# A change to a kernel

A Trainium2 kernel in raw Bass. Each change is traced through the code before it is run; then its result is given, and at the end why.

## The inputs

From the reference program:

~~~python
kernel_name = 'mk_gnn_preln_d4_gnn_r16_3c1c4b'
~~~

The reference program's inputs, by name, type and shape:

~~~text
x: float32 [3125, 128]
src: int32 [100000]
dst: int32 [100000]
edge_type_16: int32 [100000]
edge_weight: float32 [100000]
L0_gnn_W1: float32 [128, 128]
L0_gnn_a_src1: float32 [4, 32]
L0_gnn_a_dst1: float32 [4, 32]
L0_gnn_b1: float32 [128]
L0_gnn_W2: float32 [128, 128]
L0_gnn_a_src2: float32 [4, 32]
L0_gnn_a_dst2: float32 [4, 32]
L0_gnn_b2: float32 [128]
L1_gnn_weights: float32 [4, 128, 128]
L2_gnn_Wself1: float32 [128, 128]
L2_gnn_Wneigh1: float32 [128, 128]
L2_gnn_b1: float32 [128]
L2_gnn_Wself2: float32 [128, 128]
L2_gnn_Wneigh2: float32 [128, 128]
L2_gnn_b2: float32 [128]
L2_gnn_Wself3: float32 [128, 128]
L2_gnn_Wneigh3: float32 [128, 128]
L2_gnn_b3: float32 [128]
L2_gnn_Wskip1: float32 [128, 128]
L2_gnn_Wskip2: float32 [128, 128]
L2_gnn_g1: float32 [128]
L2_gnn_beta1: float32 [128]
L2_gnn_g2: float32 [128]
L2_gnn_beta2: float32 [128]
L2_gnn_g3: float32 [128]
L2_gnn_beta3: float32 [128]
L2_gnn_a1: float32 []
L2_gnn_a2: float32 []
L2_gnn_a3: float32 []
L3_gnn_edge_emb_W: float32 [16, 32]
L3_gnn_msg_W: float32 [128, 160]
L3_gnn_msg_b: float32 [128]
L3_gnn_upd_W: float32 [128, 128]
L3_gnn_upd_b: float32 [128]
L3_gnn_ln_g: float32 [128]
L3_gnn_ln_b: float32 [128]
~~~

## The kernel

This version passes the check below. Parts that the changes do not touch are left out, as marked.

~~~python
from contextlib import ExitStack
import concourse.bass as bass
from concourse import mybir
F32 = mybir.dt.float32
I32 = mybir.dt.int32
ALU = mybir.AluOpType
ACT = mybir.ActivationFunctionType
AX = mybir.AxisListType
N = 3125
D = 128
E = 100000
HEADS = 4
HC = D // HEADS
TYPES = 16
TP = 125
NT = N // TP
CH = 7
# ... lines 18 to 27 stand in the diff
    def __call__(self, ins):
        ins.then_inc(self.sem, 1)
        self.n += 1
        self.eng.wait_ge(self.sem, self.n + self.off)
def sweep(eng, n, body):
    def at(t):
        return (NT * n + t) % 3, (NT * n + t) // 3
    body(0, *at(0))
    with eng.Fori(0, 7) as i:
        for u in range(3):
            slot, turn = at(1 + u)
# ... lines 39 to 56 stand in the diff
                 out):
    with ExitStack() as ctx:
        def sb(name, shape, dt=F32):
            return ctx.enter_context(nc.sbuf_tensor(name, shape, dt))
        sems = {}
        def S(name):
            if name not in sems:
                sems[name] = ctx.enter_context(nc.semaphore(name))
            return sems[name]
        count_d = nc.dram_tensor("edge_count", [N * NP + JUNK, 1], F32).ap()
        weight_d = nc.dram_tensor("edge_weight_sum", [N * NP + JUNK, 1], F32).ap()
        count_m = count_d[0:N * NP, :].rearrange("(n d) o -> n (d o)", d=NP)
        weight_m = weight_d[0:N * NP, :].rearrange("(n d) o -> n (d o)", d=NP)
        table_d = nc.dram_tensor("message_table", [TYPES * N, D], F32).ap()
        agg_d = nc.dram_tensor("message_sum", [N + JUNK, D], F32).ap()
        fm = sb("feature_major", [128, 9 * NP])
        def arr(k):
            return fm[:, k * NP:(k + 1) * NP]
        X, Dinv, H, Sf, Df, P0, P1, P2, P3 = (arr(k) for k in range(9))
        seg = fm[0:TP, 5 * NP:9 * NP].rearrange("p (h n) -> p h n", h=HEADS)
        tiles = sb("tiles", [128, 3 * NP])
        A = [tiles[0:TP, s * NP:(s + 1) * NP] for s in range(3)]
        NM = sb("node_major", [TP, NT, D])
        hs = sb("stationary_tile", [TP, 3, D])
        edges = sb("edges", [TP, 3, EC], I32)
        srcI, dstI, typeI = (edges[:, k, :] for k in range(3))
# ... lines 83 to 92 left out
        def col(name):
            if name not in col_at:
                col_at[name] = len(col_at)
                assert len(col_at) <= 64
            return cols[:, col_at[name]:col_at[name] + 1]
        s8 = sb("s8", [TP, NT * HEADS])
        s2 = sb("s2", [TP, NT * HEADS])
# ... lines 100 to 107 stand in the diff
              for s in range(3)]
# ... lines 109 to 138 stand in the diff
        SIN = [H, Df, Sf]
        NM_ATT, NM_V, NM_S, NM_MSG, NM_LAST = [1, 2], [3, 4, 5], [6, 7, 8], 9, 10
        SEG_ALL = [HEADS * NT * (k + 1) + 3 * HEADS for k in range(2)]
        BIG = ctx.enter_context(nc.psum_tensor("BIG", [128, CH, 512], F32))
        SM = ctx.enter_context(nc.psum_tensor("SM", [128, 512], F32))
# ... lines 144 to 167 left out
        def _(sp):
# ... lines 169 to 171 left out
            for n, a in vec:
                a = a if len(a.shape) == 1 else a.rearrange("h c -> (h c)")
                sp.dma_start(col(n), a.rearrange("(p o) -> p o", o=1)).then_inc(S("params"), 16)
            for n, a in (("a1", a1), ("a2", a2), ("a3", a3)):
                sp.dma_start(col(n), a.rearrange("(o k) -> o k", o=1).to_broadcast([128, 1])).then_inc(S("params"), 16)
            sp.dma_start(msge[:, :], msgW[:, D:D + 32]).then_inc(S("params"), 16)
            sp.dma_start(msgb_row[:, :], msgb.rearrange("(o p) -> o p", o=1)).then_inc(S("params"), 16)
# ... lines 179 to 193 stand in the diff
                        sp.wait_ge(S("seg_step"), t * HEADS + (HEADS * NT * k + HEADS))
                    else:
                        sp.wait_ge(S("tile_free"), t + (NT * (k - 2) + 1))
                    sp.dma_start(A[s], matrix[bass.ds(t * TP, TP), :] if not isinstance(t, int)
                                 else matrix[t * TP:(t + 1) * TP, :]).then_inc(S(f"tile_in{s}"), 16)
                sweep(sp, k, body)
            def attention(layer):
                for q in range(CH):
                    base = 25 * (CH * layer + q)
                    def body(t, s, turn):
                        sp.wait_ge(S("w_made"), t + (base + 1))
# ... lines 205 to 210 stand in the diff
                if layer:
                    sp.wait_ge(S("attended"), 1 * CH)
                stream(count_m, k)
                k += 1
# ... lines 215 to 220 stand in the diff
            for j in range(3):
                stream(count_m, k)
                k += 1
            for j in range(TYPES):
                sp.wait_ge(S("table_made"), j + 1)
# ... lines 226 to 233 left out
        def _(pool):
            o = Order(pool, S("pool_order"))
            o(nc.gpsimd.memset(A[0], 0.0))
            pool.nop().then_inc(S("zero_tile"), 1)
            o(nc.gpsimd.memset(ones_m, 1.0))
            o(nc.gpsimd.memset(mean_m, 1.0 / D))
            for m in (ident, selA, selB, denA, denB, block_m):
                o(nc.gpsimd.memset(m, 0.0))
            o(nc.gpsimd.memset(pick[:, :, :], 0.0))
# ... lines 243 to 256 stand in the diff
                o(nc.gpsimd.memset(pick[HC * h:HC * h + 1, h, :], 1.0))
            for g, (sel, den) in enumerate(((selA, denA), (selB, denB))):
                for e in range(2):
# ... lines 260 to 313 stand in the diff
            pool.wait_ge(S("gather_index"), 1)
            gather(0, 0)
# ... lines 316 to 337 stand in the diff
            pe.nop().then_inc(S("tile_free"), 3)
            pe.nop().then_inc(S("hp_free"), 3)
            def mm(out_ap, lhsT, rhs, start=True, stop=True):
                return nc.tensor.matmul(out_ap, lhsT, rhs, start=start, stop=stop)
            def product(terms, sources_ready, done):
                for sem, v in sources_ready:
                    pe.wait_ge(S(sem), v)
                for b in range(CH):
                    for j, (w, a) in enumerate(terms):
                        last = mm(big[:, b, :], w, a[:, b * CW:(b + 1) * CW], j == 0, j == len(terms) - 1)
# ... lines 348 to 352 left out
            def to_node_major(a, ready):
                for sem, v in ready:
                    pe.wait_ge(S(sem), v)
                for t in range(NT):
                    last = nc.tensor.transpose(bigT[0:TP, t, :], a[:, t * TP:(t + 1) * TP], ident)
                last.then_inc(S("turned"), 1)
            def to_feature_major(ready):
                for sem, v in ready:
                    pe.wait_ge(S(sem), v)
# ... lines 362 to 372 stand in the diff
                    pe.wait_ge(S(f"tile_in{s}"), (turn + 1) * 16)
                    pe.wait_ge(S("hs_ready"), t + (25 * j + 1))
                    first, stop = isinstance(t, int) and t == 0, isinstance(t, int) and t == NT - 1
                    for b in range(CH):
                        last = mm(big[:, b, :], hs[:, s, :], A[s][:, b * CW:(b + 1) * CW], first, stop)
                    last.then_inc(S("tile_free"), 1)
# ... lines 379 to 382 left out
            for layer in range(2):
# ... lines 384 to 386 left out
                product([(W, H if layer == 0 else P1)], [("gat_in", 1) if layer == 0 else ("attended", CH)], "gat_h")
                product([(asel, H)], [("gat_h_copied", layer + 1), ("gat_sel", layer + 1)], "gat_s")
                product([(adel, H)], [("gat_s_copied", layer + 1)], "gat_d")
# ... lines 390 to 410 stand in the diff
                        for b in range(CH):
                            last = mm(big[:, b, :], ones_m[0:TP, :], A[s][:, b * CW:(b + 1) * CW], first, stop)
                        last.then_inc(S("deg_used"), 1)
# ... lines 414 to 443 left out
                    def body(t, s, turn):
                        pe.wait_ge(S("hp_made"), t * 2 + (2 * base + 2))
                        pe.wait_ge(S("w_made"), t + (base + 4))
                        first, stop = isinstance(t, int) and t == 0, isinstance(t, int) and t == NT - 1
                        for h in range(HEADS):
                            g, e = h // 2, h % 2
                            last = mm(BIG[:, g, 0:CW], hp[s][:, g, e * 128:(e + 1) * 128], U[s][:, h, :],
                                      first and e == 0, stop and e == 1)
                        last.then_inc(S("hp_free"), 1)
# ... lines 453 to 482 left out
            for t in range(NT):
                last = mm(bigT[0:TP, t, :], H[:, t * TP:(t + 1) * TP], asel)
            last.then_inc(S("msg_x"), 1)
            pe.wait_ge(S("nm_ready"), NM_MSG)
            for k in range(TYPES):
# ... lines 488 to 510 stand in the diff
            to_node_major(X, [("x_final", 1)])
        @block.scalar
        def _(act):
            o = Order(act, S("act_order"))
            A_ = nc.scalar.activation
# ... lines 516 to 530 left out
                def body(t, s, turn):
                    act.wait_ge(S("tile_free"), t + (NT * j + 1))
                    src_t = NM[:, t, :] if isinstance(t, int) else NM[:, bass.ds(t, 1), :].rearrange("p o n -> p (o n)")
                    A_(hs[:, s, :], src_t, ACT.Copy).then_inc(S("hs_ready"), 1)
# ... lines 535 to 537 left out
            for layer in range(2):
# ... lines 539 to 541 left out
                A_(ch(Sf), big, ACT.Copy).then_inc(S("gat_s_copied"), 1)
                act.wait_ge(S("gat_d"), layer + 1)
                A_(ch(Df), big, ACT.Copy).then_inc(S("gat_d_copied"), 1)
                turned_skip[0] += 1
                copy_nm()
# ... lines 547 to 565 stand in the diff
                    if q >= 2:
                        act.wait_ge(S("u_made"), 25 * HEADS * (CH * layer + q - 1))
                    for k in range(2):
                        for h in range(HEADS):
                            n = ((layer * CH + q) * 2 + k) * HEADS + h
                            act.wait_ge(S("row_made"), n + 1)
                            A_(rows[:, q % 2, k, h, :], BIG[0:TP, 4 + h % 2, 0:CW], ACT.Copy).then_inc(S("row_copied"), 1)
                copy_rows(0)
                for q in range(CH):
                    if q + 1 < CH:
# ... lines 576 to 581 stand in the diff
                            sc = s2[:, c:c + 1] if isinstance(t, int) else s2[:, bass.ds(c, 1)]
                            A_(U[s][:, h, :], U[s][:, h, :], ACT.Exp, bias=sc).then_inc(S("exp_made"), 1)
                    sweep(act, CH * layer + q, body)
                    act.wait_ge(S("hp_free"), base + NT + 3)
                    A_(accs[:, :, :], BIG[:, 0:2, 0:CW], ACT.Copy).then_inc(S("acc_copied"), 1)
                    act.wait_ge(S("att_scaled"), layer * CH + q + 1)
                    A_(P1[:, q * CW:(q + 1) * CW], P1[:, q * CW:(q + 1) * CW], ACT.Relu,
                       bias=col("b1") if layer == 0 else col("b2")).then_inc(S("attended"), 1)
# ... lines 590 to 617 left out
            A_(TR, bigT[0:TP, 0:TYPES, :], ACT.Copy).then_inc(S("table_types_copied"), 1)
            for k in range(TYPES):
                act.wait_ge(S("table_sum"), k + 1)
                if k >= 2:
                    act.wait_ge(S(f"table_out{k % 2}"), 16 * (k // 2))
# ... lines 623 to 645 stand in the diff
        def _(dve):
            v = nc.vector
            o = Order(dve, S("dve_order"))
            dve.nop().then_inc(S("seg_step"), 3 * HEADS)
            dve.nop().then_inc(S("w_made"), 3)
# ... lines 651 to 670 left out
            dve.wait_ge(S("params"), 16 * n_loads)
            dve.wait_ge(S("fm_turned"), 1)
# ... lines 673 to 703 stand in the diff
                o(v.tensor_scalar(adel, block_m, col("ad1" if layer == 0 else "ad2"), None, ALU.mult))
                signal("gat_sel")
                dve.wait_ge(S("turned"), 2 * layer + 1)
                o(v.tensor_copy(s1[:, :].rearrange("p (t h) -> p t h", h=HEADS),
                                bigT[0:TP, 0:NT, :].rearrange("p t (h c) -> p t h c", c=HC)[:, :, :, 0]))
                o(v.tensor_scalar(s8[:, :], s1[:, :], 0.8, None, ALU.mult))
                o(v.tensor_scalar(s2[:, :], s1[:, :], 0.2, None, ALU.mult))
# ... lines 711 to 735 stand in the diff
                    o(v.tensor_scalar(ch(Dinv), big, 1.0, None, ALU.max))
                    signal("deg_read")
                    o(v.reciprocal(Dinv, Dinv))
# ... lines 739 to 749 stand in the diff
                o(v.tensor_tensor(P0, P0, Df, ALU.add))
                o(v.scalar_tensor_tensor(P0, P0, 0.2, P0, ALU.mult, ALU.max))
                o(v.tensor_tensor(P1, Df, P0, ALU.subtract))
# ... lines 753 to 759 left out
                for q in range(CH):
                    n = CH * layer + q
                    base = NT * n
                    def logits(t, s):
                        dve.wait_ge(S("hp_free"), t + (base + 1))
                        for h in range(HEADS):
                            c = t * HEADS + h
                            sc = s8[:, c:c + 1] if isinstance(t, int) else s8[:, bass.ds(c, 1)]
                            v.scalar_tensor_tensor(U[s][:, h, :], rows[:, q % 2, 0, h, :], sc, rows[:, q % 2, 1, h, :],
                                                   ALU.add, ALU.max).then_inc(S("u_made"), 1)
                    def body(t, s, turn):
                        if not (isinstance(t, int) and t == NT - 1):
# ... lines 772 to 779 stand in the diff
                    cut = slice(q * CW, (q + 1) * CW)
                    dve.wait_ge(S("att_placed"), n + 1)
                    o(v.tensor_tensor(P2[:, cut], P3[:, cut], H[:, cut], ALU.mult))
# ... lines 783 to 816 left out
            for j in range(3):
# ... lines 818 to 831 left out
                o(v.tensor_scalar(P3, P2, 0.0, col(f"a{j + 1}"), ALU.min, ALU.mult))
                o(v.scalar_tensor_tensor((Sf, Df, P2)[j], P2, 0.0, P3, ALU.max, ALU.add))
                signal("sage_prev")
# ... lines 835 to 843 stand in the diff
            dve.wait_ge(S("table_types_copied"), 1)
            for k in range(TYPES):
                if k >= 2:
# ... lines 847 to 853 stand in the diff
            signal("agg_scaled")
            dve.wait_ge(S("upd_out"), 1)
            o(v.scalar_tensor_tensor(ch(P1), big, col("updb"), ch(H), ALU.add, ALU.add))
# ... lines 857 to 884 left out
~~~

## The check

Each version is built for the chip and then run in the instruction-level simulator with its race detector on. The run must end, and the outputs must be finite and agree with the reference within bounds. A version can fail by a data race, a semaphore race, a deadlock, NaN or inf, wrong values, a read of memory that it has not written, or a refusal by the build. The simulator fills memory that was never written with NaN and refuses most reads of bytes that still belong to an earlier tile.

## Change 1, to the kernel above

~~~diff
--- before.py
+++ after.py
@@ -18,10 +18,11 @@
 CW = 448
 NP = CH * CW
 EC = E // TP
-NPAIR = EC // 2
-JUNK = 2 * TP
-ABSENT = -1e30
-assert TP * NT == N and NP >= N and EC % 4 == 0 and NT == 1 + 3 * 7 + 3
+G = 4
+STEPS = EC // G
+JUNK = G * TP
+ABSENT = 1e30
+assert TP * NT == N and NP >= N and STEPS * G == EC and STEPS % 2 == 0 and NT == 1 + 3 * 7 + 3
 class Order:
     def __init__(self, eng, sem):
         self.eng, self.sem, self.n, self.off = eng, sem, 0, 0
@@ -39,18 +40,20 @@
             body(i * 3 + (1 + u), slot, i + turn)
     for t in range(22, NT):
         body(t, *at(t))
-def pairs(eng, body, order=None, steps=0):
+def steps(eng, body, order=None, ordered=0):
     body(0, 0, True)
     body(1, 1, True)
     start = order.n if order else 0
-    with eng.Fori(1, NPAIR // 2) as i:
+    with eng.Fori(1, STEPS // 2) as i:
         for u in range(2):
             if order:
-                order.off = (i - 1) * (2 * steps)
+                order.off = (i - 1) * (2 * ordered)
             body(i * 2 + u, u, False)
     if order:
-        assert order.n == start + 2 * steps
-        order.n, order.off = start + 2 * steps * (NPAIR // 2 - 1), 0
+        assert order.n == start + 2 * ordered
+        order.n, order.off = start + 2 * ordered * (STEPS // 2 - 1), 0
+def group(i):
+    return slice(G * i, G * i + G) if isinstance(i, int) else bass.ds(i * G, G)
 def graph_layers(nc, x, src, dst, etype, eweight, W1, as1, ad1, b1, W2, as2, ad2, b2, LW,
                  Wself1, Wneigh1, sb1, Wself2, Wneigh2, sb2, Wself3, Wneigh3, sb3, Wskip1, Wskip2,
                  g1, beta1, g2, beta2, g3, beta3, a1, a2, a3, embW, msgW, msgb, updW, updb, lng, lnb,
@@ -100,8 +103,9 @@
         s1 = sb("s1", [TP, NT * HEADS])
         smax = sb("smax", [TP, NT, HEADS])
         ident, mean_m, ones_m, block_m = mat("ident"), mat("mean"), mat("ones"), mat("block")
-        junk_i = sb("junk_i", [TP, 4], I32)
-        junk_f = sb("junk_f", [TP, 4])
+        zeros = sb("zeros", [TP, 512])[:, :]
+        junk_i = sb("junk_i", [TP, 2 * G], I32)
+        junk_f = sb("junk_f", [TP, 2 * G])
         U = [tiles[0:TP, s * 1792:(s + 1) * 1792].rearrange("p (h n) -> p h n", h=HEADS) for s in range(3)]
         B = [tiles[0:TP, 5376 + s * CW:5376 + (s + 1) * CW] for s in range(3)]
         hp = [tiles[0:TP, 6720 + s * 512:6720 + (s + 1) * 512].rearrange("p (g n) -> p g n", g=2)
@@ -109,30 +113,30 @@
         smaxD = tiles[0:TP, 0:NT * D]
         accs = tiles[:, 8256:8256 + 2 * CW].rearrange("p (g n) -> p g n", g=2)
         rows = fm[0:TP, 3 * NP:3 * NP + 4 * 1792].rearrange("p (s k h n) -> p s k h n", s=2, k=2, h=HEADS)
-        e0 = 5 * NP
-        keyF = fm[0:TP, e0:e0 + EC]
-        junkD = fm[0:TP, e0 + EC:e0 + 2 * EC]
-        wF = fm[0:TP, e0 + 2 * EC:e0 + 3 * EC]
-        e1 = e0 + 3 * EC
-        eq = fm[0:TP, e1:e1 + 1000].rearrange("p (s a n) -> p s a n", s=2, a=2)
-        eqo = fm[0:TP, e1 + 1000:e1 + 1250]
-        msg = fm[0:TP, e1 + 1280:e1 + 1280 + 512].rearrange("p (s a n) -> p s a n", s=2, a=2)
-        summed = fm[0:TP, e1 + 1792:e1 + 1792 + 512].rearrange("p (s a n) -> p s a n", s=2, a=2)
-        gidx = fm[0:TP, e1 + 2304:e1 + 2304 + EC + 4].bitcast(I32)
-        keyW = fm[0:TP, e1 + 3112:e1 + 3112 + EC]
-        junkW = fm[0:TP, e1 + 3912:e1 + 3912 + EC]
-        earlier = sb("earlier", [TP, 2, 2 * TP])
-        ks = sb("key_slot", [TP, 2, 2])
-        ws = sb("value_slot", [TP, 2, 2, 2])
-        vs = sb("sum_slot", [TP, 2, 2, 2])
-        dup = sb("repeats", [TP, 2, 2])
-        jk = sb("junk_step", [TP, 2, 2])
-        idx = sb("target", [TP, 2, 2], I32)
-        jkw = sb("junk_step_w", [TP, 2, 2])
-        idxw = sb("target_w", [TP, 2, 2], I32)
-        gs = sb("gather_index", [TP, 2, 2], I32)
+        e0, ecp = 5 * NP, EC + 2 * G
+        keyF, junkD, wF, keyW, junkW = (fm[0:TP, e0 + k * ecp:e0 + (k + 1) * ecp] for k in range(5))
+        gidx = wF.bitcast(I32)
+        e1 = e0 + 5 * ecp
+        eq = fm[0:TP, e1:e1 + 4000].rearrange("p (s b n) -> p s b n", s=2, b=G)
+        eq_diagonal = [fm[0:TP, e1 + 2000 * s:e1 + 2000 * s + 2500].rearrange("p (b n) -> p b n", n=(G + 1) * TP)[:, :, 0:TP]
+                       for s in range(2)]
+        eqd = fm[0:TP, e1 + 4500:e1 + 5500].rearrange("p (s b n) -> p s b n", s=2, b=G)
+        assert e1 + 5500 <= 9 * NP
+        later = sb("later", [TP, TP])
+        ks = sb("key_slot", [TP, 2, G])
+        ws = sb("value_slot", [TP, 2, G, 2])
+        vs = sb("count_slot", [TP, 2, G])
+        jk = sb("junk_step", [TP, 2, G])
+        idx = sb("target", [TP, 2, G], I32)
+        gs = sb("gather_index", [TP, 2, G], I32)
+        wsum = sb("weight_sums", [TP, EC])
+        widx = sb("weight_targets", [TP, EC], I32)
+        wvs = sb("weight_slot", [TP, 2, G])
+        wis = sb("weight_target_slot", [TP, 2, G], I32)
         TR = fm[0:TP, 3 * NP:3 * NP + TYPES * D].rearrange("p (k n) -> p k n", k=TYPES)
         tab = [tiles[0:TP, s * NT * D:(s + 1) * NT * D].rearrange("p (t n) -> p t n", t=NT) for s in range(2)]
+        msg, summed = (tiles[0:TP, s * 1024:(s + 1) * 1024].rearrange("p (s b n) -> p s b n", s=2, b=G)
+                       for s in (0, 1))
         LN = [(X, Sf, Df, Df), (X, P2, P3, P3), (X, P2, P3, P3), (P1, P2, P3, P3), (P1, P2, P3, P3),
               (P1, P2, P3, P3), (X, P2, P3, P3), (P1, P2, P3, P3)]
         V = [H, Sf, Df, P0]
@@ -179,15 +183,14 @@
             sp.dma_start(emb[:, :], embW).then_inc(S("params"), 16)
             for k, a in enumerate((src, dst, etype)):
                 sp.dma_start(edges[:, k, :], a.rearrange("(p c) -> p c", p=TP)).then_inc(S("params"), 16)
-            sp.dma_start(wF, eweight.rearrange("(p c) -> p c", p=TP)).then_inc(S("weights_loaded"), 16)
+            sp.dma_start(wF[:, 0:EC], eweight.rearrange("(p c) -> p c", p=TP)).then_inc(S("weights_loaded"), 16)
             sp.wait_ge(S("zero_tile"), 1)
-            with sp.Fori(0, NT) as t:
-                sp.dma_start(count_m[bass.ds(t * TP, TP), :], A[0]).then_inc(S("cleared"), 16)
-                sp.dma_start(weight_m[bass.ds(t * TP, TP), :], A[0]).then_inc(S("cleared"), 16)
-            for m in (count_d, weight_d):
-                sp.dma_start(m[N * NP:, :].rearrange("(p o) n -> p (o n)", p=TP), A[0][:, 0:2]).then_inc(S("cleared"), 16)
+            for m, flat, sem in ((count_m, count_d, "count_cleared"), (weight_m, weight_d, "weight_cleared")):
+                with sp.Fori(0, NT) as t:
+                    sp.dma_start(m[bass.ds(t * TP, TP), :], A[0]).then_inc(S(sem), 16)
+                sp.dma_start(flat[N * NP:, :].rearrange("(p o) n -> p (o n)", p=TP), A[0][:, 0:G]).then_inc(S(sem), 16)
             for k in range(0, (N + JUNK) // TP):
-                sp.dma_start(agg_d[k * TP:(k + 1) * TP, :], A[0][:, 0:D]).then_inc(S("cleared"), 16)
+                sp.dma_start(agg_d[k * TP:(k + 1) * TP, :], A[0][:, 0:D]).then_inc(S("sums_cleared"), 16)
             def stream(matrix, k):
                 def body(t, s, turn):
                     if k < 2:
@@ -205,6 +208,8 @@
                         rows_t = bass.ds(t * TP, TP) if not isinstance(t, int) else slice(t * TP, (t + 1) * TP)
                         sp.dma_start(B[s], count_m[rows_t, q * CW:(q + 1) * CW]).then_inc(S(f"block_in{s}"), 16)
                     sweep(sp, CH * layer + q, body)
+            sp.wait_ge(S("weight_cleared"), 16 * (NT + 1))
+            sp.wait_ge(S("sums_cleared"), 16 * ((N + JUNK) // TP))
             sp.wait_ge(S("count_done"), 1)
             k = 0
             for layer in range(2):
@@ -215,6 +220,7 @@
                 sp.wait_ge(S("seg_step"), SEG_ALL[layer])
                 attention(layer)
             sp.wait_ge(S("attended"), 2 * CH)
+            sp.wait_ge(S("weights_added"), 16 * EC)
             for j in range(3):
                 stream(weight_m, k)
                 k += 1
@@ -243,14 +249,13 @@
             o(nc.gpsimd.memset(X[:, N:NP], 0.0))
             o(nc.gpsimd.memset(ws[:, :, :, :], 1.0))
             o(nc.gpsimd.memset(col("eps5"), 1e-5))
-            o(nc.gpsimd.memset(earlier[:, :, :], 1.0))
-            o(nc.gpsimd.memset(earlier[:, 0, TP:2 * TP], 0.0))
+            o(nc.gpsimd.memset(col("absent"), ABSENT))
+            o(nc.gpsimd.memset(zeros, 0.0))
+            o(nc.gpsimd.memset(later[:, :], 1.0))
             o(nc.gpsimd.affine_select(out=ident, in_=ident, compare_op=ALU.not_equal, fill=1.0,
                                       base=0, pattern=[[-1, 128]], channel_multiplier=1))
-            for a in range(2):
-                cut = earlier[:, a, a * TP:(a + 1) * TP]
-                o(nc.gpsimd.affine_select(out=cut, in_=cut, compare_op=ALU.is_gt, fill=0.0, base=0,
-                                          pattern=[[-1, TP]], channel_multiplier=1))
+            o(nc.gpsimd.affine_select(out=later[:, :], in_=later[:, :], compare_op=ALU.is_gt, fill=0.0, base=0,
+                                      pattern=[[1, TP]], channel_multiplier=-1))
             for h in range(HEADS):
                 r = slice(HC * h, HC * (h + 1))
                 o(nc.gpsimd.memset(block_m[r, r], 1.0))
@@ -260,54 +265,42 @@
                     f = slice(64 * g + HC * e, 64 * g + HC * e + HC)
                     o(nc.gpsimd.tensor_copy(sel[64 * e:64 * e + HC, f], ident[64 * e:64 * e + HC, 64 * e:64 * e + HC]))
                     o(nc.gpsimd.memset(den[64 * e + HC:64 * e + HC + 1, f], 1.0))
-            o(nc.gpsimd.iota(junk_i[:, 0:2], pattern=[[TP, 2]], base=N * NP, channel_multiplier=1))
-            o(nc.gpsimd.iota(junk_i[:, 2:4], pattern=[[TP, 2]], base=N, channel_multiplier=1))
+            o(nc.gpsimd.iota(junk_i[:, 0:G], pattern=[[TP, G]], base=N * NP, channel_multiplier=1))
+            o(nc.gpsimd.iota(junk_i[:, G:2 * G], pattern=[[TP, G]], base=N, channel_multiplier=1))
             pool.nop().then_inc(S("consts_made"), 1)
-            pool.wait_ge(S("cleared"), 16 * (2 * NT + 2 + (N + JUNK) // TP))
+            pool.wait_ge(S("count_cleared"), 16 * (NT + 1))
             def scatter(i, s, first):
                 pool.wait_ge(S("edge_index"), i + 1)
                 pool.wait_ge(S("edge_sums"), i + 1)
-                for m, to, c, sem in ((weight_d, idxw, 0, "weights_added"), (count_d, idx, 1, "counts_added")):
-                    if not (first and s == 0):
-                        pool.wait_ge(S(sem), i * 32)
-                    pool.nop(nofuse=True)
-                    for a in range(2):
-                        nc.gpsimd.indirect_dma_start(
-                            out=m, out_offset=bass.IndirectOffsetOnAxis(ap=to[:, s, a:a + 1], axis=0),
-                            in_=vs[:, s, a, c:c + 1], in_offset=None, bounds_check=N * NP + JUNK - 1,
-                            compute_op=ALU.add).then_inc(S(sem), 16)
-            pairs(pool, scatter)
-            pool.wait_ge(S("counts_added"), 32 * NPAIR)
-            pool.wait_ge(S("weights_added"), 32 * NPAIR)
+                if not (first and s == 0):
+                    pool.wait_ge(S("counts_added"), i * (16 * G))
+                pool.nop(nofuse=True)
+                for a in range(G):
+                    nc.gpsimd.indirect_dma_start(
+                        out=count_d, out_offset=bass.IndirectOffsetOnAxis(ap=idx[:, s, a:a + 1], axis=0),
+                        in_=vs[:, s, a:a + 1], in_offset=None, bounds_check=N * NP + JUNK - 1,
+                        compute_op=ALU.add).then_inc(S("counts_added"), 16)
+            steps(pool, scatter)
+            pool.wait_ge(S("counts_added"), 16 * EC)
             pool.nop().then_inc(S("count_done"), 1)
-            for layer in range(2):
-                def body(t, s, turn):
-                    pool.wait_ge(S(f"tile_in{s}"), (turn + 1) * 16)
-                    if layer == 0:
-                        pool.wait_ge(S("deg_used"), t + 1)
-                    pool.nop(nofuse=True)
-                    nc.gpsimd.tensor_scalar(A[s], A[s], 0.5, ABSENT, ALU.is_lt, ALU.mult).then_inc(S("mask_made"), 1)
-                sweep(pool, layer, body)
-                pool.wait_ge(S("seg_step"), SEG_ALL[layer])
-                for s in range(3):
-                    o(nc.gpsimd.memset(hp[s], 0.0))
-                    for e in range(2):
-                        o(nc.gpsimd.memset(hp[s][:, :, 192 * e + HC:192 * e + HC + 1], 1.0))
-                pool.wait_ge(S("nm_ready"), NM_ATT[layer])
-                for q in range(CH):
-                    base = 25 * (CH * layer + q)
-                    def body(t, s, turn):
-                        pool.wait_ge(S("hp_free"), t + (base + 1))
-                        pool.nop(nofuse=True)
-                        t_nm = NM[:, t, :] if isinstance(t, int) else NM[:, bass.ds(t, 1), :].rearrange("p o n -> p (o n)")
-                        v = t_nm.rearrange("p (g e n) -> p g e n", g=2, e=2)
-                        for e in range(2):
-                            nc.gpsimd.tensor_copy(hp[s][:, :, 192 * e:192 * e + HC], v[:, :, e, :]).then_inc(S("hp_made"), 1)
-                    sweep(pool, CH * layer + q, body)
+            pool.wait_ge(S("weight_cleared"), 16 * (NT + 1))
+            def scatter_weights(i, s, first):
+                o(nc.gpsimd.tensor_copy(wvs[:, s, :], wsum[:, group(i)]))
+                o(nc.gpsimd.tensor_copy(wis[:, s, :], widx[:, group(i)]))
+                if not (first and s == 0):
+                    pool.wait_ge(S("weights_added"), i * (16 * G))
+                pool.nop(nofuse=True)
+                for a in range(G):
+                    nc.gpsimd.indirect_dma_start(
+                        out=weight_d, out_offset=bass.IndirectOffsetOnAxis(ap=wis[:, s, a:a + 1], axis=0),
+                        in_=wvs[:, s, a:a + 1], in_offset=None, bounds_check=N * NP + JUNK - 1,
+                        compute_op=ALU.add).then_inc(S("weights_added"), 16)
+            steps(pool, scatter_weights, o, 2)
+            pool.wait_ge(S("sums_cleared"), 16 * ((N + JUNK) // TP))
             pool.wait_ge(S("table_out0"), 16 * (TYPES // 2))
             pool.wait_ge(S("table_out1"), 16 * (TYPES // 2))
             def gather(i, s):
-                for a in range(2):
+                for a in range(G):
                     nc.gpsimd.indirect_dma_start(
                         out=msg[:, s, a, :], out_offset=None, in_=table_d,
                         in_offset=bass.IndirectOffsetOnAxis(ap=gs[:, s, a:a + 1], axis=0)).then_inc(S(f"gathered{s}"), 16)
@@ -316,22 +309,22 @@
             def messages(i, s, first):
                 pool.wait_ge(S("gather_index"), i + 2)
                 if not (first and s == 0):
-                    pool.wait_ge(S("msg_used"), i)
+                    pool.wait_ge(S("msg_summed"), i)
                 pool.nop(nofuse=True)
                 gather(i + 1, 1 - s)
                 pool.wait_ge(S("msg_index"), i + 1)
                 pool.wait_ge(S("msg_sums"), i + 1)
                 if not (first and s == 0):
-                    pool.wait_ge(S("messages_added"), i * 32)
+                    pool.wait_ge(S("messages_added"), i * (16 * G))
                 pool.nop(nofuse=True)
-                for a in range(2):
+                for a in range(G):
                     nc.gpsimd.indirect_dma_start(
                         out=agg_d, out_offset=bass.IndirectOffsetOnAxis(ap=idx[:, s, a:a + 1], axis=0),
                         in_=summed[:, s, a, :], in_offset=None, bounds_check=N + JUNK - 1,
                         compute_op=ALU.add).then_inc(S("messages_added"), 16)
-            pairs(pool, messages)
-            pool.wait_ge(S("messages_added"), 32 * NPAIR)
-            pool.wait_ge(S("gathered0"), 32 * (NPAIR // 2 + 1))
+            steps(pool, messages)
+            pool.wait_ge(S("messages_added"), 16 * EC)
+            pool.wait_ge(S("gathered0"), 16 * G * (STEPS // 2 + 1))
             pool.nop().then_inc(S("messages_done"), 1)
         @block.tensor
         def _(pe):
@@ -362,11 +355,26 @@
                 for t in range(NT):
                     last = nc.tensor.transpose(BIG[:, t // 4, (t % 4) * TP:(t % 4 + 1) * TP], NM[:, t, :], ident[0:TP, 0:TP])
                 last.then_inc(S("fm_turned"), 1)
-            def keys_to_rows(s):
-                for a in range(2):
-                    last = nc.tensor.transpose(SM[0:TP, a * TP:(a + 1) * TP],
+            def key_rows(i, s, loaded, done):
+                pe.wait_ge(S(loaded), i + 1)
+                for a in range(G):
+                    last = nc.tensor.transpose(BIG[0:TP, s, a * TP:(a + 1) * TP],
                                                ks[:, s, a:a + 1].to_broadcast([TP, TP]), ident[0:TP, 0:TP])
-                return last
+                last.then_inc(S(done), 1)
+            def edge_sums(i, s, first, eq_done, read, value, width, done):
+                pe.wait_ge(S(eq_done), i * (G + 1) + (G + 1))
+                if not first:
+                    for sem in read:
+                        pe.wait_ge(S(sem), i - 1)
+                for a in range(G):
+                    for b in range(G):
+                        mm(BIG[0:TP, 2 + s, a * width:(a + 1) * width], eq[:, s, b, a * TP:(a + 1) * TP], value(s, b),
+                           b == 0, b == G - 1)
+                for a in range(G):
+                    for b in range(a):
+                        mm(BIG[0:TP, 4 + s, a:a + 1], eq[:, s, b, a * TP:(a + 1) * TP], ones_m[0:TP, 0:1], b == 0, False)
+                    last = mm(BIG[0:TP, 4 + s, a:a + 1], eqd[:, s, a, :], ones_m[0:TP, 0:1], a == 0, True)
+                last.then_inc(S(done), 1)
             def aggregate(j):
                 k = 2 + j
                 def body(t, s, turn):
@@ -390,21 +398,16 @@
                 to_node_major(Sf, [("gat_d_copied", layer + 1)])
                 to_node_major(H, [("s_cols", layer + 1)])
                 if layer == 0:
+                    pe.wait_ge(S("nm_ready"), NM_ATT[0])
+                    key_rows(0, 0, "edge_slot", "edge_rows")
                     def build(i, s, first):
-                        pe.wait_ge(S("edge_slot"), i * 2 + 2)
-                        if not (first and s == 0):
-                            pe.wait_ge(S("edge_eq"), i * 2)
-                        keys_to_rows(s).then_inc(S("key_rows"), 1)
-                        pe.wait_ge(S("edge_eq"), i * 2 + 2)
-                        if not (first and s == 0):
-                            pe.wait_ge(S("edge_sums"), i)
-                        for a in range(2):
-                            for b in range(2):
-                                last = mm(SM[0:TP, 256 + 2 * a:258 + 2 * a], eq[:, s, b, a * TP:(a + 1) * TP],
-                                          ws[:, s, b, :], b == 0, b == 1)
-                        last.then_inc(S("edge_summed"), 1)
-                    pairs(pe, build)
-                    pe.wait_ge(S("nm_ready"), NM_ATT[0])
+                        key_rows(i + 1, 1 - s, "edge_slot", "edge_rows")
+                        edge_sums(i, s, first, "edge_eq", ("edge_sums", "edge_index"), lambda s, b: ws[:, s, b, :],
+                                  2, "edge_summed")
+                    steps(pe, build)
+                    pe.wait_ge(S("edge_index"), STEPS)
+                    pe.wait_ge(S("edge_sums"), STEPS)
+                    pe.wait_ge(S("edge_eq"), (G + 1) * (STEPS + 1))
                     def degree(t, s, turn):
                         pe.wait_ge(S(f"tile_in{s}"), (turn + 1) * 16)
                         first, stop = isinstance(t, int) and t == 0, isinstance(t, int) and t == NT - 1
@@ -488,23 +491,17 @@
                 mm(bigT[0:TP, k, :], embT[:, k:k + 1].to_broadcast([32, TP]), weT[:, :], True, False)
                 last = mm(bigT[0:TP, k, :], ones_m[0:1, 0:TP], msgb_row[:, :], False, True)
             last.then_inc(S("msg_t"), 1)
+            pe.wait_ge(S("table_types_copied"), 1)
+            key_rows(0, 0, "msg_slot", "msg_rows")
             def messages(i, s, first):
-                pe.wait_ge(S("msg_slot"), i + 1)
-                if not (first and s == 0):
-                    pe.wait_ge(S("msg_eq"), i * 2)
-                keys_to_rows(s).then_inc(S("dst_rows"), 1)
-                pe.wait_ge(S("msg_eq"), i * 2 + 2)
-                pe.wait_ge(S(f"gathered{s}"), i * 16 + (32 - 16 * s))
-                if not (first and s == 0):
-                    pe.wait_ge(S("msg_sums"), i)
-                for a in range(2):
-                    for b in range(2):
-                        last = mm(BIG[0:TP, 0, a * 128:(a + 1) * 128], eq[:, s, b, a * TP:(a + 1) * TP], msg[:, s, b, :],
-                                  b == 0, b == 1)
-                last.then_inc(S("msg_used"), 1)
-            pe.wait_ge(S("table_types_copied"), 1)
-            pairs(pe, messages)
-            pe.wait_ge(S("msg_sums"), NPAIR)
+                key_rows(i + 1, 1 - s, "msg_slot", "msg_rows")
+                pe.wait_ge(S(f"gathered{s}"), i * (8 * G) + (16 * G - 8 * G * s))
+                edge_sums(i, s, first, "msg_eq", ("msg_sums", "msg_index"), lambda s, b: msg[:, s, b, :],
+                          D, "msg_summed")
+            steps(pe, messages)
+            pe.wait_ge(S("msg_sums"), STEPS)
+            pe.wait_ge(S("msg_index"), STEPS)
+            pe.wait_ge(S("msg_eq"), (G + 1) * (STEPS + 1))
             to_feature_major([("agg_loaded", 16)])
             product([(adel, P0)], [("agg_scaled", 1)], "upd_out")
             layer_norm(7)
@@ -547,19 +544,34 @@
                 if layer == 0:
                     act.wait_ge(S("weights_loaded"), 16)
                     act.wait_ge(S("keys_made"), 1)
+                    def load(i, s):
+                        A_(ws[:, s, :, 0], wF[:, group(i)], ACT.Copy).then_inc(S("edge_value"), 1)
+                        act.wait_ge(S("edge_value"), i + 1)
+                        A_(ks[:, s, :], keyF[:, group(i)], ACT.Copy).then_inc(S("edge_slot"), 1)
+                    load(0, 0)
+                    load(1, 1)
                     def build(i, s, first):
-                        if not first:
-                            act.wait_ge(S("edge_index"), i - 1)
-                            act.wait_ge(S("edge_summed"), i - 1)
-                        at = slice(2 * i, 2 * i + 2) if isinstance(i, int) else bass.ds(i * 2, 2)
-                        A_(ks[:, s, :], keyF[:, at], ACT.Copy).then_inc(S("edge_slot"), 1)
-                        A_(ws[:, s, :, 0], wF[:, at], ACT.Copy).then_inc(S("edge_slot"), 1)
                         act.wait_ge(S("edge_summed"), i + 1)
                         if not first:
-                            act.wait_ge(S("counts_added"), i * 32 - 32)
-                            act.wait_ge(S("weights_added"), i * 32 - 32)
-                        A_(vs[:, s, :, :], SM[0:TP, 256:260].rearrange("p (a c) -> p a c", a=2), ACT.Copy).then_inc(S("edge_sums"), 1)
-                    pairs(act, build)
+                            act.wait_ge(S("counts_added"), i * (16 * G) - 16 * G)
+                        sums = BIG[0:TP, 2 + s, 0:2 * G].rearrange("p (a c) -> p a c", c=2)
+                        A_(wsum[:, group(i)], sums[:, :, 0], ACT.Copy).then_inc(S("weight_sum"), 1)
+                        act.wait_ge(S("weight_sum"), i + 1)
+                        A_(vs[:, s, :], sums[:, :, 1], ACT.Copy).then_inc(S("edge_sums"), 1)
+                        act.wait_ge(S("edge_index"), i + 1)
+                        load(i + 2, s)
+                    steps(act, build)
+                def mask(t, s, turn):
+                    act.wait_ge(S(f"tile_in{s}"), (turn + 1) * 16)
+                    if layer == 0:
+                        act.wait_ge(S("deg_used"), t + 1)
+                    A_(A[s], A[s], ACT.Relu, bias=col("absent")[0:TP, :], scale=-ABSENT).then_inc(S("mask_made"), 1)
+                sweep(act, layer, mask)
+                act.wait_ge(S("seg_step"), SEG_ALL[layer])
+                for s in range(3):
+                    o(A_(hp[s], zeros.rearrange("p (g n) -> p g n", g=2), ACT.Copy))
+                    for e in range(2):
+                        o(A_(hp[s][:, :, 192 * e + HC:192 * e + HC + 1], ones_m[0:TP, 0:2].unsqueeze(2), ACT.Copy))
                 act.wait_ge(S("self_logit"), layer + 1)
                 A_(P3, P3, ACT.Exp).then_inc(S("self_weight"), 1)
                 def copy_rows(q):
@@ -576,6 +588,11 @@
                         copy_rows(q + 1)
                     base = 25 * (CH * layer + q)
                     def body(t, s, turn):
+                        act.wait_ge(S("hp_free"), t + (base + 1))
+                        t_nm = NM[:, t, :] if isinstance(t, int) else NM[:, bass.ds(t, 1), :].rearrange("p o n -> p (o n)")
+                        heads = t_nm.rearrange("p (g e n) -> p g e n", g=2, e=2)
+                        for e in range(2):
+                            A_(hp[s][:, :, 192 * e:192 * e + HC], heads[:, :, e, :], ACT.Copy).then_inc(S("hp_made"), 1)
                         for h in range(HEADS):
                             act.wait_ge(S("u_made"), t * HEADS + (HEADS * base + h + 1))
                             c = t * HEADS + h
@@ -623,23 +640,23 @@
                 A_(tab[k % 2], tab[k % 2], ACT.Relu).then_inc(S("table_made"), 1)
             act.wait_ge(S("dst_made"), 1)
             def index_slot(i, s):
-                at = slice(2 * i, 2 * i + 2) if isinstance(i, int) else bass.ds(i * 2, 2)
-                A_(gs[:, s, :], gidx[:, at], ACT.Copy).then_inc(S("gather_index"), 1)
+                A_(gs[:, s, :], gidx[:, group(i)], ACT.Copy).then_inc(S("gather_index"), 1)
             index_slot(0, 0)
             index_slot(1, 1)
+            def load_key(i, s):
+                A_(ks[:, s, :], keyF[:, group(i)], ACT.Copy).then_inc(S("msg_slot"), 1)
+            load_key(0, 0)
+            load_key(1, 1)
             def messages(i, s, first):
+                act.wait_ge(S(f"gathered{s}"), i * (8 * G) + (16 * G - 8 * G * s))
+                index_slot(i + 2, s)
+                act.wait_ge(S("msg_summed"), i + 1)
                 if not first:
-                    act.wait_ge(S("msg_index"), i - 1)
-                at = slice(2 * i, 2 * i + 2) if isinstance(i, int) else bass.ds(i * 2, 2)
-                A_(ks[:, s, :], keyF[:, at], ACT.Copy).then_inc(S("msg_slot"), 1)
-                act.wait_ge(S(f"gathered{s}"), i * 16 + (32 - 16 * s))
-                index_slot(i + 2, s)
-                act.wait_ge(S("msg_used"), i + 1)
-                if not first:
-                    act.wait_ge(S("messages_added"), i * 32 - 32)
-                A_(summed[:, s, :, :], BIG[0:TP, 0, 0:2 * D].rearrange("p (a n) -> p a n", a=2),
-                   ACT.Copy).then_inc(S("msg_sums"), 1)
-            pairs(act, messages)
+                    act.wait_ge(S("messages_added"), i * (16 * G) - 16 * G)
+                A_(summed[:, s, :, :], BIG[0:TP, 2 + s, :].rearrange("p (a n) -> p a n", a=G), ACT.Copy).then_inc(S("msg_sums"), 1)
+                act.wait_ge(S("msg_index"), i + 1)
+                load_key(i + 2, s)
+            steps(act, messages)
             layer_norm(7)
             copy_nm()
         @block.vector
@@ -673,31 +690,33 @@
             from_turned(None, X, None)
             layer_norm(0, H)
             signal("gat_in")
-            def edge_steps(rows, used, index_ready, eq_done, writers, weights=False):
+            def edge_steps(rows, summed_up, index_ready, eq_done, written, weights):
+                def equal(i, s, reused):
+                    dve.wait_ge(S(rows), i + 1)
+                    if reused:
+                        dve.wait_ge(S(summed_up), i - 1)
+                    for b in range(G):
+                        v.tensor_scalar(eq[:, s, b, :], BIG[0:TP, s, 0:G * TP], ks[:, s, b:b + 1], None,
+                                        ALU.is_equal).then_inc(S(eq_done), 1)
+                    dve.wait_ge(S(eq_done), i * (G + 1) + G)
+                    v.tensor_tensor(eqd[:, s, :, :], eq_diagonal[s], later[:, :].unsqueeze(1).to_broadcast([TP, G, TP]),
+                                    ALU.mult).then_inc(S(eq_done), 1)
                 def body(i, s, first):
-                    dve.wait_ge(S(rows), i + 1)
+                    equal(i + 1, 1 - s, not (first and s == 0))
+                    dve.wait_ge(S(summed_up), i + 1)
+                    repeats = BIG[0:TP, 4 + s, 0:G]
+                    o(v.scalar_tensor_tensor(jk[:, s, :], repeats, 1.0, junkD[:, group(i)], ALU.min, ALU.mult))
+                    if weights:
+                        o(v.scalar_tensor_tensor(junkW[:, group(i)], repeats, 1.0, junkW[:, group(i)], ALU.min, ALU.mult))
+                        o(v.tensor_tensor(widx[:, group(i)], junkW[:, group(i)], keyW[:, group(i)], ALU.add))
                     if not first:
-                        dve.wait_ge(S(used), i - 1)
-                    for a in range(2):
-                        v.tensor_scalar(eq[:, s, a, :], SM[0:TP, 0:2 * TP], ks[:, s, a:a + 1], None,
-                                        ALU.is_equal).then_inc(S(eq_done), 1)
-                    dve.wait_ge(S(eq_done), i * 2 + 2)
-                    at = slice(2 * i, 2 * i + 2) if isinstance(i, int) else bass.ds(i * 2, 2)
-                    for a in range(2):
-                        o(v.tensor_tensor_reduce(eqo, eq[:, s, a, :], earlier[:, a, :], 1.0, 0.0, ALU.mult, ALU.add,
-                                                 dup[:, s, a:a + 1]))
-                    o(v.scalar_tensor_tensor(jk[:, s, :], dup[:, s, :], 1.0, junkD[:, at], ALU.min, ALU.mult))
-                    if not first:
-                        for w in writers:
-                            dve.wait_ge(S(w), i * 32 - 32)
-                    if weights:
-                        o(v.scalar_tensor_tensor(jkw[:, s, :], dup[:, s, :], 1.0, junkW[:, at], ALU.min, ALU.mult))
-                        o(v.tensor_tensor(idxw[:, s, :], jkw[:, s, :], keyW[:, at], ALU.add))
+                        dve.wait_ge(S(written), i * (16 * G) - 16 * G)
                     v.tensor_tensor(idx[:, s, :], jk[:, s, :], ks[:, s, :], ALU.add).then_inc(S(index_ready), 1)
-                pairs(dve, body, o, 5 if weights else 3)
+                equal(0, 0, False)
+                steps(dve, body, o, 3 if weights else 1)
             def junk_steps(at, junk=junkD, key=keyF):
-                for a in range(2):
-                    cut = slice(a, EC, 2)
+                for a in range(G):
+                    cut = slice(a, EC, G)
                     o(v.tensor_scalar(junk[:, cut], key[:, cut], -1.0, junk_f[:, at + a:at + a + 1], ALU.mult, ALU.add))
             for layer in range(2):
                 o(v.tensor_scalar(asel, block_m, col("as1" if layer == 0 else "as2"), None, ALU.mult))
@@ -711,25 +730,28 @@
                 signal("s_cols")
                 if layer == 0:
                     o(v.tensor_copy(junk_f[:, :], junk_i[:, :]))
-                    o(v.tensor_copy(keyF, dstI))
-                    o(v.scalar_tensor_tensor(keyF, srcI, float(NP), keyF, ALU.mult, ALU.add))
+                    dve.wait_ge(S("weights_loaded"), 16)
+                    for a in (keyF, wF):
+                        o(v.memset(a[:, EC:], 0.0))
+                    o(v.tensor_copy(keyF[:, 0:EC], dstI))
+                    o(v.scalar_tensor_tensor(keyF[:, 0:EC], srcI, float(NP), keyF[:, 0:EC], ALU.mult, ALU.add))
                     junk_steps(0)
-                    o(v.tensor_copy(keyW, srcI))
-                    o(v.scalar_tensor_tensor(keyW, dstI, float(NP), keyW, ALU.mult, ALU.add))
+                    o(v.tensor_copy(keyW[:, 0:EC], srcI))
+                    o(v.scalar_tensor_tensor(keyW[:, 0:EC], dstI, float(NP), keyW[:, 0:EC], ALU.mult, ALU.add))
                     junk_steps(0, junkW, keyW)
                     signal("keys_made")
-                    edge_steps("key_rows", "edge_summed", "edge_index", "edge_eq", ("weights_added", "counts_added"), True)
+                    edge_steps("edge_rows", "edge_summed", "edge_index", "edge_eq", "counts_added", True)
                     dve.wait_ge(S("count_done"), 1)
                 def body(t, s, turn):
                     dve.wait_ge(S("mask_made"), t + (NT * layer + 1))
                     for h in range(HEADS):
                         if isinstance(t, int) and t == 0:
-                            v.tensor_scalar(seg[:, h, :], A[s], s1[:, h:h + 1], None, ALU.add).then_inc(S("seg_step"), 1)
+                            v.tensor_scalar(seg[:, h, :], A[s], s1[:, h:h + 1], None, ALU.subtract).then_inc(S("seg_step"), 1)
                             continue
                         c = t * HEADS + h
                         sc = s1[:, c:c + 1] if isinstance(t, int) else s1[:, bass.ds(c, 1)]
                         dve.wait_ge(S("seg_step"), t * HEADS + (HEADS * NT * layer + h + 1 - HEADS + 3 * HEADS))
-                        v.scalar_tensor_tensor(seg[:, h, :], A[s], sc, seg[:, h, :], ALU.add, ALU.max).then_inc(S("seg_step"), 1)
+                        v.scalar_tensor_tensor(seg[:, h, :], A[s], sc, seg[:, h, :], ALU.subtract, ALU.min).then_inc(S("seg_step"), 1)
                 sweep(dve, layer, body)
                 if layer == 0:
                     dve.wait_ge(S("deg_used"), NT)
@@ -739,11 +761,11 @@
                 for t in range(NT):
                     dve.wait_ge(S("seg_turned"), NT * layer + t + 1)
                     v.tensor_reduce(smax[:, t, :], BIG[0:TP, t % CH, 0:HEADS * TP].rearrange("p (h n) -> p h n", h=HEADS),
-                                    AX.X, ALU.max).then_inc(S("smax_made"), 1)
+                                    AX.X, ALU.min).then_inc(S("smax_made"), 1)
                 dve.wait_ge(S("smax_made"), NT * (layer + 1))
-                v.tensor_copy(smaxD.rearrange("p (n c) -> p n c", c=HC),
-                              smax[:, :, :].rearrange("p t h -> p (t h)").unsqueeze(2).to_broadcast([TP, NT * HEADS, HC])
-                              ).then_inc(S("smax_spread"), 1)
+                v.tensor_scalar(smaxD.rearrange("p (n c) -> p n c", c=HC),
+                                smax[:, :, :].rearrange("p t h -> p (t h)").unsqueeze(2).to_broadcast([TP, NT * HEADS, HC]),
+                                -1.0, None, ALU.mult).then_inc(S("smax_spread"), 1)
                 dve.wait_ge(S("smax_turned"), layer + 1)
                 from_turned(ALU.max, P0, Sf)
                 o(v.tensor_copy(P0[:, N:NP], Sf[:, N:NP]))
@@ -772,8 +794,8 @@
                             logits(t + 1, (s + 1) % 3)
                         dve.wait_ge(S("exp_made"), t * HEADS + (HEADS * base + HEADS))
                         dve.wait_ge(S(f"block_in{s}"), (turn + 1) * 16)
-                        v.tensor_tensor(U[s], U[s], B[s].unsqueeze(1).to_broadcast([TP, HEADS, CW]),
-                                        ALU.mult).then_inc(S("w_made"), 1)
+                        v.scalar_tensor_tensor(U[s], U[s], 1.0, B[s].unsqueeze(1).to_broadcast([TP, HEADS, CW]),
+                                               ALU.min, ALU.mult).then_inc(S("w_made"), 1)
                     dve.wait_ge(S("row_copied"), 2 * HEADS * (n + 1))
                     logits(0, base % 3)
                     sweep(dve, n, body)
@@ -835,9 +857,10 @@
             o(v.tensor_tensor(X, X, P2, ALU.add))
             layer_norm(6, H)
             signal("h3_ready")
-            o(v.tensor_copy(keyF, dstI))
-            junk_steps(2)
-            o(v.memset(gidx[:, EC:EC + 4], 0))
+            o(v.tensor_copy(keyF[:, 0:EC], dstI))
+            o(v.memset(keyF[:, EC:], 0.0))
+            junk_steps(G)
+            o(v.memset(gidx[:, EC:], 0))
             o(v.scalar_tensor_tensor(gidx[:, 0:EC], typeI, float(N), srcI, ALU.mult, ALU.add))
             signal("dst_made")
             dve.wait_ge(S("nm_ready"), NM_MSG)
@@ -847,7 +870,7 @@
                     dve.wait_ge(S(f"table_out{k % 2}"), 16 * (k // 2))
                 v.tensor_tensor(tab[k % 2], NM[:, :, :], TR[:, k, :].unsqueeze(1).to_broadcast([TP, NT, D]),
                                 ALU.add).then_inc(S("table_sum"), 1)
-            edge_steps("dst_rows", "msg_used", "msg_index", "msg_eq", ("messages_added",))
+            edge_steps("msg_rows", "msg_summed", "msg_index", "msg_eq", "messages_added", False)
             dve.wait_ge(S("fm_turned"), 2)
             from_turned(ALU.mult, P0, Dinv)
             o(v.memset(P0[:, N:NP], 0.0))
~~~

### Trace

1. The diff, hunk by hunk.
 - Constants: G=4, STEPS=200, JUNK=500, ABSENT=+1e30. `pairs` becomes `steps`; `group(i)` added.
 - Buffers: `zeros`, `later`, `wsum`, `widx`, `wvs`, `wis` new. keyF, junkD, wF, keyW, junkW, eq, eqd re-laid in `fm`. msg and summed move to `tiles`.
 - SP: `cleared` split in three; `weights_added` awaited before the weight streams.
 - Pool: four scatters per step, a separate `scatter_weights`, gathers of four; mask and hp work removed.
 - PE: `key_rows`, one step ahead, and `edge_sums` in BIG banks 0 to 5.
 - ACT: `load`, wsum/vs copies, mask, hp fill and copy, `load_key`.
 - DVE: `equal` one step ahead; min in place of max; a clamp at 1.0; padded key memsets.

2. Layout. e0=15680 and ecp=808, so keyF is 15680..16488, wF 17296..18104, and e1=19720. eq ends at 23720, eqd spans 24220..25220, and 9*NP=28224. The diagonal stride is 625=500+125, so block b starts at b*500+b*125, which is right for both slots. `group(201)` is 804:808, inside 808, and `memset(a[:, EC:], 0.0)` fills it for keyF and wF. SBUF grows by about 8 KiB; hidden allocations prevent an exact total.

3. Are repeats counted properly? `later` keeps 1 where j-p>0. Bank 4+s column a sums equality over b<a plus p<j within a, so only the first occurrence keeps its key and the others go to distinct junk rows (125*4=500). Keys stay below 9.81M, under 2^24. The group sums over all b are complete. Values close.

4. Edge pipeline, first trips. ACT runs load(0) and load(1). PE issues key_rows(0), key_rows(1), then waits edge_eq 5. DVE runs equal(0), equal(1), then waits edge_summed 1. ACT copies sums, waits edge_index 1 and runs load(2); PE key_rows(2) waits edge_slot 3. `written` is awaited only from i=2 at 64, which scatter(0) supplies. No cycle appears.

5. Bank reuse. key_rows(i+1) rewrites the bank read by equal(i-1); PE had waited edge_eq (i-1)*5+5 before. edge_sums(i) rewrites banks 2+s and 4+s after edge_sums and edge_index reach i-1, meaning step i-2 is evacuated. eq slot reuse waits `summed_up` i. Parallel readers use different banks: ACT 2+s, DVE 4+s and 0/1. Closed by those waits.

6. Last build trip, i=199. key_rows(200) and equal(200) run beyond the work; PE waits edge_eq 5*201=1005 before degree writes. ACT load(201) reads keyF and wF padding after its last edge_sums increment. Does seg, written by DVE over these bytes, race with it? ACT's own `mask` follows on that FIFO engine, and DVE waits `mask_made` before seg. That closes this stage.

7. Order counts. Three ordered ops per edge step with weights, one without, two in `scatter_weights`; `steps` asserts agree. wvs slot s is rewritten at step i after step i-1 awaited (i-1)*64, so step i-2's DMAs are finished. wsum and widx were awaited through edge_sums and edge_index. Clears are awaited at 16*26.

8. Mask. Relu(-1e30*a+1e30) gives 1e30 for a=0 and 0 for integer a>=1. A-s1 with min, then times -1, reproduces the maximum. Clamping U at 1.0 before the product leaves valid edges essentially unchanged and stops an inf times zero.

9. hp on ACT. Copies wait hp_free t+base+1, with 3 initial credits, so they need PE step t-3 only; its w_made needs an earlier exp. No cycle. hp's initial fill waits SEG_ALL, after all A use. `zeros` and `absent` are memset before consts_made, which the key preparation precedes. The removed nm_ready wait concerned NM, which ACT itself writes; in layer 0 the build chain passes through nm_ready on PE, and the `o` fills follow copy_nm on ACT's FIFO.

10. Message stage, first trips. index_slot(0), index_slot(1), load_key(0), load_key(1) are unconditional. The gathered thresholds are 64, 64, 128, matching slots. msg and summed overlay tab, but pool waits table_out0 and table_out1 at 128 before the first gather. gathered0 totals 16*4*101, agreeing with the final wait.

11. Last message trip, i=199. ACT runs the gathered wait, index_slot(201), waits msg_summed 200, writes summed with msg_sums, then `act.wait_ge(S("msg_index"), i + 1)` and `load_key(i + 2, s)`. That last line reads keyF[:, 804:808], columns 16484..16488 of fm, and raises msg_slot to 202. The question is who awaits it.

12. The largest msg_slot wait is PE's key_rows(200), needing 201. msg_eq 1005, msg_sums 200 and msg_index 200 all can be met before load_key(201) runs; msg_sums precedes it on ACT.

13. Next writer of those bytes: P0 is columns 15680..18816. Directly after edge_steps, DVE does `dve.wait_ge(S("fm_turned"), 2)` and `from_turned(ALU.mult, P0, Dinv)`, whose destination, by its use before, is P0. Columns 804..808 of P0 are exactly the padding that load_key(201) reads.

14. Trace fm_turned 2 backward: PE to_feature_major, agg_loaded, SP's load, then pool's messages_done, which rests on messages_added and gathered0. Those rest on ACT only through msg_sums 200 and gather_index, both earlier in ACT's queue than load_key(201). PE's waits before the transposes add nothing later from ACT. The hidden SP lines 226 to 233 and from_turned's body could hold another wait, but no printed line suggests one on msg_slot.

15. Could step 6's closure apply here? There ACT's mask followed and DVE awaited it. Here ACT's next work is layer_norm(7), which follows DVE's P1 update, itself after the P0 write. So no ACT event after load_key(201) reaches DVE first. index_slot(201) by contrast precedes msg_sums(199) on a FIFO engine and is covered.

16. Weighing: values, pipelines and space hold as far as printed. The one opening is the trailing prefetch read of keyF in the message stage against DVE's write of P0. In time the read would usually finish long before, so the values should survive, but nothing orders the pair, and a race detector judges by ordering. The forecast is a data race.

Verdict before the run: it fails with a data race (chance of passing: 29 in 100).

### Result

The version failed with a data race.

~~~text
RaceCondition: Single-core race (core 0)
WRITE(feature_major) without proper synchronization with prior op READ(feature_major) which is Activation instruction #3928, but this WRITE is only synchronized with Activation instructions through #3927.
Prior Instruction I-9408 : ACT Activation out=[dt.float32@key_slot_set+4:[[8, 125], [1, 4]]] in=[dt.float32@feature_major_set:R[Activation_tmp_9406][[28224, 125], [1, 4]], 0, 1, 0] func=ActivationFunctionType.Copy  update:S[msg_slot]++1
Current Instruction I-13005 : DVE TensorTensor wait:S[fm_turned]>=2 out=[dt.float32@feature_major_set+15680:[[28224, 128], [1, 3000]]] in=[dt.float32@BIG_set:[[3584, 128], [512, 6], [1, 500]], dt.float32@feature_major_set+3136:[[28224, 128], [1, 3000]]] op=AluOpType.mult  update:S[dve_order]++1
~~~

## Trying a fix

Steps 11 to 15 found this fault. Activation #3928 is `load_key(201)`, raising `msg_slot` to 202; the DVE write from column 15680 is `from_turned(ALU.mult, P0, Dinv)`, whose `fm_turned` wait orders it only through #3927. DVE must also await all `STEPS + 2` key loads.

~~~diff
--- before.py
+++ after.py
@@ -872,4 +872,5 @@
                                 ALU.add).then_inc(S("table_sum"), 1)
             edge_steps("msg_rows", "msg_summed", "msg_index", "msg_eq", "messages_added", False)
+            dve.wait_ge(S("msg_slot"), STEPS + 2)
             dve.wait_ge(S("fm_turned"), 2)
             from_turned(ALU.mult, P0, Dinv)
~~~

Two initial loads and 200 in the loop give exactly 202 increments, so the wait covers the last read of `keyF`. ACT reaches that load after `msg_index` 200, which DVE raises inside `edge_steps`, before the new wait, so no deadlock forms. The edge stage is already closed through `mask_made`. No buffer is added. The remaining risk is a later fault in left-out code that this race hid. Chance of passing: 88 in 100.

The patched version passed the check.

The run confirms that the added wait closes the reported race and bares no further fault that the check reports; the patched version was not run on a chip. For the check it cures the fault with a real order from the last key load to the write of P0. It gives up only the freedom of that write to overlap the load. A wait for the same count on PE, beside its `msg_sums` wait before `to_feature_major`, would also serve by the code.

## Why change 1 failed

A write by one compute engine must be synchronized with every earlier read of its bytes by another compute engine, surplus prefetch reads included; the message shows it for this pair. Before the change ACT's key copy opened each step and the summed copy closed it, so the waits on `msg_sums` covered every key read. By the code a chip's values are safe: slot 1 is never read after the last copy, and a read cannot alter P0. That is not run.

On a chip. Only the checker objects to this; by the code and the pages no harm to the result on a chip follows (not run).

The trace in hindsight. The forecast of a data race was right. Steps 11 to 14 decided it. Step 2's "about 8 KiB" is 7,092 bytes per partition from the printed allocations. Step 7's "Clears are awaited at 16*26" omits `sums_cleared`, awaited at 16*29. Step 9's "which the key preparation precedes" is reversed: the preparation uses `junk_i`, made before `consts_made`; its waiter is not printed. Step 14's "only through msg_sums 200 and gather_index" leaves out `msg_slot` up to 201, through `key_rows` and `msg_index`; those loads are earlier on ACT, so its finding holds. Steps 13 and 14 leaned on the left-out `from_turned` body and SP lines; the message settles both. The pass of the patched version bears out the finding, and also step 6, whose edge stage was left without an added wait.

To carry over. When a loop is changed to prefetch at its end, follow the last trip's surplus read to the next writer of its source bytes, and check that a wait ahead of that write, on the writer's engine or in a chain of waits that reaches it, counts that read's own increment, that of a later compute instruction on its engine, or a signal behind an explicit drain there.
